# A change to a kernel

A Trainium2 kernel in raw Bass. Each change is traced through the code before it is run; then its result is given, and at the end why.

## The inputs

From the reference program:

~~~python
kernel_name = 'mk_sandwich_d1_jaxref_r8_e17496'
_drawn_inputs = setup_inputs
def setup_inputs(seed: int=0):
    np.random.seed(seed)
    _w = jnp.asarray
    def _L0_attn_setup():
        import math
        import jax, jax.numpy as jnp
        import numpy as np
        N_HEADS = 16
        D_EMBED = 128
        key = jax.random.key(seed)
        ks = jax.random.split(key, 5)
        b, l, d = (2, 256, D_EMBED)
        return {'x': jax.random.normal(ks[0], (b, l, d), dtype=jnp.float32), 'w_in': jax.random.normal(ks[1], (3 * d, d), dtype=jnp.float32) * 0.02, 'b_in': jax.random.normal(ks[2], (3 * d,), dtype=jnp.float32) * 0.02, 'w_out': jax.random.normal(ks[3], (d, d), dtype=jnp.float32) * 0.02, 'b_out': jax.random.normal(ks[4], (d,), dtype=jnp.float32) * 0.02}
    _L0_attn_in = _L0_attn_setup()
    def _L0_ffn_setup():
        import jax, jax.numpy as jnp
        import numpy as np
        E = 8
        K = 2
        D = 128
        H = 342
        B, S = (2, 256)
        def _moe_forward(x, centroid, Wg, bg, W1, b1, W2, b2):
            T = x.shape[0] * x.shape[1]
            xs = x.reshape(T, D)
            d2 = jnp.sum(xs * xs, axis=-1, keepdims=True) + jnp.sum(centroid * centroid, axis=-1)[None, :] - 2.0 * (xs @ centroid.T)
            dist = jnp.sqrt(jnp.maximum(d2, 1e-12))
            w, sel = jax.lax.top_k(dist, K)
            w = jax.nn.softmax(w.astype(jnp.float32), axis=1).astype(x.dtype)
            we = jnp.zeros((T, E), dtype=x.dtype).at[jnp.arange(T)[:, None], sel].add(w)
            out = jnp.zeros_like(xs)
            for e in range(E):
                h = jax.nn.silu(xs @ Wg[e] + bg[e]) * (xs @ W1[e] + b1[e])
                out = out + we[:, e:e + 1] * (h @ W2[e] + b2[e])
            return out.reshape(x.shape)
        key = jax.random.key(seed)
        ks = jax.random.split(key, 9)
        scale = 0.02
        return {'x': jax.random.normal(ks[0], (B, S, D), dtype=jnp.float32), 'centroid': jax.random.normal(ks[1], (E, D), dtype=jnp.float32), 'Wg': jax.random.normal(ks[2], (E, D, H), dtype=jnp.float32) * scale, 'bg': jnp.zeros((E, H), dtype=jnp.float32), 'W1': jax.random.normal(ks[3], (E, D, H), dtype=jnp.float32) * scale, 'b1': jnp.zeros((E, H), dtype=jnp.float32), 'W2': jax.random.normal(ks[4], (E, H, D), dtype=jnp.float32) * scale, 'b2': jnp.zeros((E, D), dtype=jnp.float32)}
    _L0_ffn_in = _L0_ffn_setup()
    _d = {'L0_attn_x': _L0_attn_in['x'], 'L0_attn_w_in': _L0_attn_in['w_in'], 'L0_attn_b_in': _L0_attn_in['b_in'], 'L0_attn_w_out': _L0_attn_in['w_out'], 'L0_attn_b_out': _L0_attn_in['b_out'], 'L0_ffn_centroid': _L0_ffn_in['centroid'], 'L0_ffn_Wg': _L0_ffn_in['Wg'], 'L0_ffn_bg': _L0_ffn_in['bg'], 'L0_ffn_W1': _L0_ffn_in['W1'], 'L0_ffn_b1': _L0_ffn_in['b1'], 'L0_ffn_W2': _L0_ffn_in['W2'], 'L0_ffn_b2': _L0_ffn_in['b2']}
    _x0 = _d['L0_attn_x']
    _d['L0_attn_x'] = jax.random.normal(jax.random.fold_in(jax.random.key(seed), 1), (8, 256, 128), dtype=_x0.dtype)
    del _x0
    return _d
def setup_inputs(seed=0):
    import zlib
    import numpy as np
    out = dict(_drawn_inputs(seed))
    spreads = {'L0_ffn_bg': (0.0, 0.293), 'L0_ffn_b1': (0.0, 0.282), 'L0_ffn_b2': (0.0, 0.1)}
    factors = {}
    for name, (base, spread) in spreads.items():
        noise = np.random.default_rng([zlib.crc32(name.encode()), seed]).standard_normal(out[name].shape)
        drawn = base * np.exp(spread * noise) if base else spread * noise
        out[name] = jnp.asarray(drawn.astype(out[name].dtype))
    for name, factor in factors.items():
        out[name] = (out[name] * factor).astype(out[name].dtype)
    return out
~~~

## The kernel

This version passes the check below. Parts that the changes do not touch are left out, as marked.

~~~python
import concourse.bass as bass
from concourse import mybir
from contextlib import ExitStack
def need(eng, sem, value):
    if isinstance(value, int) and value <= 0:
        return
    eng.wait_ge(sem, value)
def sandwich_layer(nc, x, w_qk, b_qk, w_v, b_v, w_o, b_o, cent, wg, bg, w1, b1, w2, b2, parts, head_rows,
                   ident_in, iota_in, out):
    fp32, fp32r, u32 = mybir.dt.float32, mybir.dt.float32r, mybir.dt.uint32
    ALU, ACT, AX = mybir.AluOpType, mybir.ActivationFunctionType, mybir.AxisListType
    NB, L, D = x.shape
    T = L // 128
    E, _, H = wg.shape
    HC = 3
    HP = H // HC
# ... lines 17 to 23 stand in the diff
    LAST = NB - 1
    ctx = ExitStack()
    with ctx:
        def sb(name, shape, dt=fp32):
            return ctx.enter_context(nc.sbuf_tensor(name, shape, dt))
        def sem(name):
            return ctx.enter_context(nc.semaphore(name))
        ident = sb("ident", [128, 128])
        iota = sb("iota", [128, T, E])
        part_sel = sb("part_sel", [128, 4])
        head_sel = sb("head_sel", [128, 4])
        wqk_sb = sb("wqk_sb", [128, QK, 128])
        bqk_raw = sb("bqk_raw", [128, QK])
# ... lines 37 to 45 left out
        w_raw = [sb(f"w_raw{i}", [128, E, H]) for i in range(2)]
        w_hi = [sb(f"w_hi{i}", [128, E, H], fp32r) for i in range(2)]
        w_lo = [sb(f"w_lo{i}", [128, E, H], fp32r) for i in range(2)]
        bg_sb = sb("bg_sb", [HP, E, HC])
        b1_sb = sb("b1_sb", [HP, E, HC])
        w2_sb = sb("w2_sb", [HP + 1, E, HC, D])
        half_pow = sb("half_pow", [128, T, E])
# ... lines 53 to 55 left out
        xnT = sb("xnT", [128, L])
        y_qk = sb("y_qk", [128, QK, L])
        y_sign = sb("y_sign", [128, QK, L], fp32r)
# ... lines 59 to 65 stand in the diff
        opt = sb("opt", [128, T, D])
        optT = sb("optT", [128, L])
        attn = sb("attn", [128, T, D])
        attn_n = sb("attn_n", [128, T, D])
        x1 = sb("x1", [128, 2, T, D])
# ... lines 71 to 78 left out
        dist_sq = sb("dist_sq", [128, T, E])
        dist = sb("dist", [128, T, E])
# ... lines 81 to 90 left out
        silu = sb("silu", [HP, 2, HC, L])
# ... lines 92 to 94 left out
        acc_n = sb("acc_n", [128, T, D])
        spare = sb("spare", [128, 1])
        out_sb = sb("out_sb", [128, 2, T, D])
        stats = {k: sb(f"stats_{k}", [128, T, 6]) for k in ("in", "attn", "mid", "moe")}
        mean_var = {k: sb(f"mean_var_{k}", [128, T, 2]) for k in ("in", "attn", "mid", "moe")}
        var_eps = {k: sb(f"var_eps_{k}", [128, T]) for k in ("in", "attn", "mid", "moe")}
        rstd = {k: sb(f"rstd_{k}", [128, T]) for k in ("in", "attn", "mid", "moe")}
        psum = ctx.enter_context(nc.psum_tensor("psum", [128, 8, 512], fp32))
# ... lines 103 to 118 stand in the diff
        cent_ps_ready = sem("cent_ps_ready")
        cent_norm_done = sem("cent_norm_done")
        w_hi_done = sem("w_hi_done")
        w_lo_done = sem("w_lo_done")
# ... lines 123 to 126 left out
        xnT_ready = sem("xnT_ready")
        qk_ps = sem("qk_ps")
        qk_read = sem("qk_read")
        sign_ready = sem("sign_ready")
        part_ready = sem("part_ready")
        q_head_ready = sem("q_head_ready")
        v_ps = sem("v_ps")
        v_ready = sem("v_ready")
        scores_ready = sem("scores_ready")
        max_ready = sem("max_ready")
        exp_done = sem("exp_done")
# ... lines 138 to 149 left out
        x2T_ready = sem("x2T_ready")
# ... lines 151 to 153 left out
        dot_read = sem("dot_read")
        dist_step = sem("dist_step")
        dist_sq_ready = sem("dist_sq_ready")
        dist_ready = sem("dist_ready")
# ... lines 158 to 161 left out
        we_step = sem("we_step")
        we_ready = sem("we_ready")
        gu_ps = sem("gu_ps")
        silu_done = sem("silu_done")
        h_ready = sem("h_ready")
        y_ps = sem("y_ps")
        y_w_ready = sem("y_w_ready")
# ... lines 169 to 175 stand in the diff
            stage(1, 1)
            with eng.Fori(1, NB // 2 - 1) as r:
                stage(2 * r, 0)
                stage(2 * r + 1, 1)
            for s in range(NB - 2, NB + 2):
                stage(s, s % 2)
        def kind(s):
            if not isinstance(s, int):
                return True, True, True
            return s < NB, 1 <= s <= NB, s >= 2
# ... lines 186 to 207 stand in the diff
                need(sp, x1_ready, b - 1)
                sp.dma_start(x_sb[:, par, :, :],
                             x[bass.ds(b, 1), :, :].rearrange("b (t p) d -> p (b t) d", p=128)).then_inc(x_in[par], 16)
# ... lines 211 to 228 stand in the diff
                for t in range(T):
                    last = nc.tensor.transpose(bank[:, t * 128:(t + 1) * 128], rows[:, t, :], ident[:, :])
                last.then_inc(done, 1)
            def project_transpose(b):
                need(pe, xn_ready, b + 1)
                transpose_rows(misc[0], xn, xnT_ps)
            def project_qk(b, i):
                pe.wait_ge(qk_read, 8 * b + 2 * (i - 1)) if i >= 2 else None
                for n in range(2):
                    last = nc.tensor.matmul(misc[(i + 1) % 2][:, n * L:(n + 1) * L], wqk_sb[:, 2 * i + n, :],
                                            xnT[:, :], start=True, stop=True)
                last.then_inc(qk_ps, 1)
            def project_v(b):
                pe.wait_ge(qk_read, 8 * b + 8)
                for t in range(T):
# ... lines 244 to 262 stand in the diff
                if e == 0:
                    pe.wait_ge(h_ready, E * b + E)
                if e % 2 == 0 and e >= 4:
                    pe.wait_ge(y_w_ready, (E // 2) * b + e // 2 - 1)
                for t in range(T):
                    for c in range(HC):
                        k = HP + (c == 0)
                        last = nc.tensor.matmul(y_bank(e // 2)[:, ((e % 2) * T + t) * D:((e % 2) * T + t + 1) * D],
                                                h_sb[0:k, e, c, t * 128:(t + 1) * 128], w2_sb[0:k, e, c, :],
                                                start=(c == 0), stop=(c == HC - 1))
# ... lines 273 to 283 stand in the diff
                for c in range(HC):
                    for m in range(2):
                        hi = w_hi[m][:, e, c * HP:(c + 1) * HP]
                        lo = w_lo[m][:, e, c * HP:(c + 1) * HP]
                        dst = bank[0:HP, (m * HC + c) * L:(m * HC + c + 1) * L]
                        nc.tensor.matmul(dst, hi, x2_hi[:, :], start=True, stop=False)
                        nc.tensor.matmul(dst, hi, x2_lo[:, :], start=False, stop=False)
                        last = nc.tensor.matmul(dst, lo, x2_hi[:, :], start=False, stop=True)
                last.then_inc(gu_ps, 1)
# ... lines 293 to 333 stand in the diff
                            pe.wait_ge(qk_read, 8 * (s + 1) + 6)
                        else:
                            pe.wait_ge(dot_read, s)
                        pe.wait_ge(opt_ready, s + 1)
                        transpose_rows(misc[1], opt, optT_ps)
                    if e == 3 and has_proj:
                        project_v(s + 1)
                    if e == 4 and has_scores:
                        pe.wait_ge(optT_ready, s + 1)
                        for t in range(T):
# ... lines 344 to 360 stand in the diff
            def evacuate_xnT(b):
                act.wait_ge(xnT_ps, b + 1)
                need(act, v_ps, b)
                nc.scalar.activation(xnT[:, :], misc[0][:, 0:L], ACT.Copy).then_inc(xnT_ready, 1)
            def evacuate_qk(b, i):
                act.wait_ge(qk_ps, 4 * b + i + 1)
                if i == 0:
                    need(act, part_ready, 2 * b)
                for n in range(2):
# ... lines 370 to 383 stand in the diff
                if e >= 2:
                    act.wait_ge(h_ready, E * b + e - 1)
# ... lines 386 to 430 stand in the diff
            def ln_stats(k, src, b):
                step, n = ln_step[k], 5
# ... lines 433 to 439 left out
                nc.vector.tensor_scalar(var_eps[k][:, :], mean_var[k][:, :, 1], EPS, None, ALU.add).then_inc(step, 1)
            def ln_scale(k, dst, src, b, done):
                dve.wait_ge(ln_rstd[k], b + 1)
                for t in range(T):
                    last = nc.vector.tensor_scalar(dst[:, t, :], src[:, t, :], mean_var[k][:, t, 0:1],
                                                   rstd[k][:, t:t + 1], ALU.subtract, ALU.mult)
                last.then_inc(done, 1)
            def norm_input_stats(b, par):
                dve.wait_ge(x_in[par], 16 * ((b - par) // 2 + 1) if isinstance(b, int) else (b - par) * 8 + 16)
                ln_stats("in", x_sb[:, par, :, :], b)
            def norm_input(b, par):
# ... lines 451 to 464 stand in the diff
            def take_v(b):
                dve.wait_ge(v_ps, b + 1)
# ... lines 467 to 478 stand in the diff
                dve.wait_ge(att_w_done, b + 1)
                dve.wait_ge(v_ready, b + 1)
                need(dve, optT_ps, b)
                nc.vector.tensor_tensor(opt[:, :, :].rearrange("p t (h d) -> p (t h) d", d=HD),
                                        v_sb[:, :, :].rearrange("p t (h d) -> p (t h) d", d=HD),
                                        att_w[:, :].unsqueeze(2).to_broadcast([128, T * NH, HD]),
                                        ALU.mult).then_inc(opt_ready, 1)
            def take_attn(b):
                dve.wait_ge(attn_ps, b + 1)
                nc.vector.tensor_tensor(attn[:, :, :], misc[1][:, 0:T * D].rearrange("p (t d) -> p t d", t=T),
                                        bo_sb[:, :].unsqueeze(1).to_broadcast([128, T, D]), ALU.add).then_inc(attn_ready, 1)
                dve.wait_ge(attn_ready, b + 1)
                ln_stats("attn", attn, b)
# ... lines 492 to 497 stand in the diff
            def norm_mid(b, par):
                need(dve, x2T_ps, b)
                ln_scale("mid", x2, x1[:, par, :, :], b, x2_ready)
                dve.wait_ge(x2_ready, b + 1)
                need(dve, dist_step, 2 * b)
                for t in range(T):
                    last = nc.vector.scalar_tensor_tensor(x2_junk[:, t, :], x2[:, t, :], 1.0, x2[:, t, :],
                                                          ALU.mult, ALU.mult, accum_out=x2_norm[:, t:t + 1])
                last.then_inc(x2_norm_done, 1)
            def split_x2(b):
                dve.wait_ge(x2T_ready, b + 1)
# ... lines 509 to 513 left out
            def square_distance(b):
                dve.wait_ge(dot_ps, b + 1)
                dve.wait_ge(x2_norm_done, b + 1)
                nc.vector.scalar_tensor_tensor(dot_d[:, :, :], misc[1][:, 0:T * E].rearrange("p (t e) -> p t e", t=T),
                                               -2.0, cent_norm[:, :, :], ALU.mult, ALU.add).then_inc(dot_read, 1)
# ... lines 519 to 523 left out
            def route(b, par):
                dve.wait_ge(dist_ready, b + 1)
                nc.vector.memset(spare[:, :], 0.0)
                for t in range(T):
                    nc.vector.max(top[:, t, :], dist[:, t, :]).then_inc(route_step, 1)
                dve.wait_ge(route_step, 6 * b + 2)
                nc.vector.tensor_tensor(delta[:, par, :], top[:, :, 1], top[:, :, 0], ALU.subtract).then_inc(delta_ready, 1)
                for t in range(T):
                    nc.vector.max_index(top_idx[:, t, :], top[:, t, :], dist[:, t, :]).then_inc(route_step, 1)
                dve.wait_ge(route_step, 6 * b + 4)
                nc.vector.tensor_copy(top_idf[:, :, :], top_idx[:, :, 0:2]).then_inc(route_step, 1)
                dve.wait_ge(route_step, 6 * b + 5)
                for k in range(2):
                    last = nc.vector.tensor_tensor(pick[:, par, k, :, :], iota[:, :, :],
                                                   top_idf[:, :, k:k + 1].to_broadcast([128, T, E]), ALU.is_equal)
                last.then_inc(route_step, 1)
            def expert_weights(b, par):
                dve.wait_ge(e_delta_ready, b + 1)
                nc.vector.tensor_scalar(den[:, :], e_delta[:, :], 1.0, None, ALU.add).then_inc(we_step, 1)
                dve.wait_ge(we_step, 4 * b + 1)
                nc.vector.reciprocal(w_top[:, 0, :], den[:, :]).then_inc(we_step, 1)
                dve.wait_ge(we_step, 4 * b + 2)
                nc.vector.tensor_tensor(w_top[:, 1, :], e_delta[:, :], w_top[:, 0, :], ALU.mult).then_inc(we_step, 1)
                dve.wait_ge(we_step, 4 * b + 3)
                dve.wait_ge(route_step, 6 * b + 6)
                for k in range(2):
                    last = nc.vector.tensor_tensor(w_pick[:, k, :, :], pick[:, par, k, :, :],
                                                   w_top[:, k, :].unsqueeze(2).to_broadcast([128, T, E]), ALU.mult)
                last.then_inc(we_step, 1)
# ... lines 553 to 562 stand in the diff
                last.then_inc(h_ready, 1)
            def weight_outputs(b, pair):
# ... lines 565 to 571 stand in the diff
                                        .to_broadcast([128, 2 * T, D]),
                                        ALU.mult).then_inc(y_w_ready, 1)
# ... lines 574 to 648 stand in the diff
            def ln_root(k, b):
                pool.wait_ge(ln_step[k], 5 * b + 5)
                nc.gpsimd.tensor_tensor(rstd[k][:, :], var_eps[k][:, :], rsqrt_pow[:, :], ALU.pow).then_inc(ln_rstd[k], 1)
# ... lines 652 to 667 stand in the diff
                        pool.wait_ge(acc_step, (E - 1) * b + 2 * pair - 1 + a)
                        nc.gpsimd.tensor_tensor(acc[:, :], acc[:, :], ya[a], ALU.add).then_inc(acc_step, 1)
            def stage(s, par):
# ... lines 671 to 692 stand in the diff
            nc.gpsimd.memset(h_sb[:, :, 0, :], 1.0).then_inc(fills, 1)
# ... lines 694 to 699 stand in the diff
def kernel(L0_attn_x, L0_attn_w_in, L0_attn_b_in, L0_attn_w_out, L0_attn_b_out, L0_ffn_centroid, L0_ffn_Wg, L0_ffn_bg,
           L0_ffn_W1, L0_ffn_b1, L0_ffn_W2, L0_ffn_b2):
# ... lines 702 to 716 left out
    iota = np.tile(np.arange(experts, dtype=np.float32), (128, 2, 1))
# ... lines 718 to 737 left out
~~~

## The check

Each version is built for the chip and then run in the instruction-level simulator with its race detector on. The run must end, and the outputs must be finite and agree with the reference within bounds. A version can fail by a data race, a semaphore race, a deadlock, NaN or inf, wrong values, a read of memory that it has not written, or a refusal by the build. The simulator fills memory that was never written with NaN and refuses most reads of bytes that still belong to an earlier tile. The race detector takes semaphore waits and drains, with what follows from them, as order. Queue order serves between TensorE's matmuls and transposes, except in the row-tile case below; on another engine it does not order a compute instruction's write after an earlier compute instruction's read, whatever the distance. It also counts as data races, when nothing orders them, two engines on one PSUM bank and 32-partition quadrant, reads included; two matmuls from different row tiles of one tiling mode into one bank and quadrant; and two Pool instructions in which different Q7 cores both read or both write the same 16 partitions, the cores being counted from each operand's start partition. A wait on an engine's compute instruction covers its earlier compute instructions. Most reads of SBUF or PSUM bytes last written under another tensor's name are refused, padding included.

## Change 1, to the kernel above

~~~diff
--- before.py
+++ after.py
@@ -17,7 +17,7 @@
     NH = 16
     HD = D // NH
     G = 4
-    SG = T * G
+    NU = NH * T // 2
     QK = 2 * G
     SCALE = float(HD) ** -0.5
     EPS = 1e-5
@@ -59,7 +59,7 @@
         qk_part = sb("qk_part", [128, QK, L], fp32r)
         q_head = sb("q_head", [128, G, 4, L], fp32r)
         v_sb = sb("v_sb", [128, T, D])
-        neg_max = sb("neg_max", [128, SG, 4])
+        neg_max = sb("neg_max", [128, NU, 2])
         row_sum = sb("row_sum", [128, T * NH])
         rec_sum = sb("rec_sum", [128, T * NH])
         att_w = sb("att_w", [128, T * NH])
@@ -103,16 +103,19 @@
         misc = [psum[:, 6, :], psum[:, 7, :]]
         def gu_bank(e):
             return psum[:, 3 * (e % 2):3 * (e % 2) + 3, :].rearrange("p a b -> p (a b)")
-        def score_bank(g):
-            return psum[:, 2 * (g % 2):2 * (g % 2) + 2, :].rearrange("p a b -> p (a b)")
+        def score_bank(u):
+            return psum[:, (0, 1, 3, 4)[u % 4], :]
         def y_bank(pair):
-            return psum[:, 4 + pair % 2, :]
+            return psum[:, 2 + 3 * (pair % 2), :]
         consts_in = sem("consts_in")
+        ident_in_sem = sem("ident_in_sem")
+        qk_w_in = sem("qk_w_in")
         proj_w_in = sem("proj_w_in")
-        moe_w_in = sem("moe_w_in")
+        w_raw_in = [sem("w_gate_in"), sem("w_up_in")]
+        moe_b_in = sem("moe_b_in")
         moe_w2_in = sem("moe_w2_in")
         x_in = [sem("x_in0"), sem("x_in1")]
-        out_sent = [sem("out_sent0"), sem("out_sent1")]
+        out_sent = sem("out_sent")
         fills = sem("fills")
         bqk_scaled = sem("bqk_scaled")
         cent_sq_done = sem("cent_sq_done")
@@ -169,7 +172,7 @@
         acc_step = sem("acc_step")
         acc_n_ready = sem("acc_n_ready")
         out_ready = sem("out_ready")
-        N_CONST, N_PROJ, N_MOE, N_W2 = 4 * 16, 7 * 16, 4 * 16, 2 * 16
+        N_CONST, N_QK, N_PROJ, N_MOE, N_W2 = 3 * 16, 2 * 16, 5 * 16, 2 * 16, 2 * 16
         block = ctx.enter_context(nc.Block())
         def stages(eng, stage):
             stage(0, 0)
@@ -186,22 +189,22 @@
         @block.sync
         def _(sp):
             sp.dma_start(x_sb[:, 0, :, :], x[0].rearrange("(t p) d -> p t d", p=128)).then_inc(x_in[0], 16)
-            sp.dma_start(ident[:, :], ident_in).then_inc(consts_in, 16)
+            sp.dma_start(ident[:, :], ident_in).then_inc(ident_in_sem, 16)
+            sp.dma_start(wqk_sb[:, :, :], w_qk).then_inc(qk_w_in, 16)
+            sp.dma_start(bqk_raw[:, :], b_qk).then_inc(qk_w_in, 16)
             sp.dma_start(part_sel[:, :], parts).then_inc(consts_in, 16)
             sp.dma_start(head_sel[:, :], head_rows).then_inc(consts_in, 16)
-            sp.dma_start(wqk_sb[:, :, :], w_qk).then_inc(proj_w_in, 16)
-            sp.dma_start(bqk_raw[:, :], b_qk).then_inc(proj_w_in, 16)
+            sp.dma_start(iota[:, :, :], iota_in).then_inc(consts_in, 16)
             sp.dma_start(wv_sb[:, :], w_v).then_inc(proj_w_in, 16)
             sp.dma_start(bv_sb[:, :], b_v).then_inc(proj_w_in, 16)
             sp.dma_start(x_sb[:, 1, :, :], x[1].rearrange("(t p) d -> p t d", p=128)).then_inc(x_in[1], 16)
             sp.dma_start(wo_sb[:, :], w_o).then_inc(proj_w_in, 16)
             sp.dma_start(bo_sb[:, :], b_o).then_inc(proj_w_in, 16)
             sp.dma_start(cent_sb[:, :], cent).then_inc(proj_w_in, 16)
-            sp.dma_start(iota[:, :, :], iota_in).then_inc(consts_in, 16)
-            sp.dma_start(w_raw[0][:, :, :], wg.rearrange("e d h -> d e h")).then_inc(moe_w_in, 16)
-            sp.dma_start(w_raw[1][:, :, :], w1.rearrange("e d h -> d e h")).then_inc(moe_w_in, 16)
-            sp.dma_start(bg_sb[:, :, :], bg).then_inc(moe_w_in, 16)
-            sp.dma_start(b1_sb[:, :, :], b1).then_inc(moe_w_in, 16)
+            sp.dma_start(w_raw[0][:, :, :], wg.rearrange("e d h -> d e h")).then_inc(w_raw_in[0], 16)
+            sp.dma_start(w_raw[1][:, :, :], w1.rearrange("e d h -> d e h")).then_inc(w_raw_in[1], 16)
+            sp.dma_start(bg_sb[:, :, :], bg).then_inc(moe_b_in, 16)
+            sp.dma_start(b1_sb[:, :, :], b1).then_inc(moe_b_in, 16)
             sp.dma_start(w2_sb[0:HP, :, :, :], w2.rearrange("e (c p) d -> p e c d", p=HP)).then_inc(moe_w2_in, 16)
             sp.dma_start(w2_sb[HP:HP + 1, :, 0, :], b2.rearrange("(a e) d -> a e d", a=1)).then_inc(moe_w2_in, 16)
             def load(b, par):
@@ -211,18 +214,18 @@
             def store(b, par):
                 need(sp, out_ready, b + 1)
                 sp.dma_start(out[bass.ds(b, 1), :, :].rearrange("b (t p) d -> p (b t) d", p=128),
-                             out_sb[:, par, :, :]).then_inc(out_sent[par], 16)
+                             out_sb[:, par, :, :]).then_inc(out_sent, 16)
             load(2, 0)
             with sp.Fori(1, NB // 2 - 1) as r:
                 load(2 * r + 1, 1)
                 store(2 * r - 2, 0)
+                sp.wait_ge(out_sent, 16 * (2 * r - 1))
                 load(2 * r + 2, 0)
                 store(2 * r - 1, 1)
             load(LAST, 1)
             for b in range(NB - 4, NB):
                 store(b, b % 2)
-            sp.wait_ge(out_sent[0], 16 * NB // 2)
-            sp.wait_ge(out_sent[1], 16 * NB // 2)
+            sp.wait_ge(out_sent, 16 * NB)
         @block.tensor
         def _(pe):
             def transpose_rows(bank, rows, done):
@@ -244,19 +247,19 @@
                     last = nc.tensor.matmul(misc[0][:, t * D:(t + 1) * D], xnT[:, t * 128:(t + 1) * 128],
                                             wv_sb[:, :], start=True, stop=True)
                 last.then_inc(v_ps, 1)
-            def scores(s, gi):
-                t, g = gi // G, gi % G
-                if gi == 0:
+            def scores(s, u):
+                t, g, half = u // (2 * G), u // 2 % G, u % 2
+                if u == 0:
                     pe.wait_ge(part_ready, 2 * s + 2)
-                if t == 0:
+                if t == 0 and half == 0:
                     pe.wait_ge(q_head_ready, G * s + g + 1)
-                if gi < 2:
-                    need(pe, h_ready, E * (s - 2) + E - 1 + gi)
+                if u < 4:
+                    need(pe, h_ready, E * (s - 2) + E - 1 + u // 2)
                 else:
-                    pe.wait_ge(exp_done, SG * s + gi - 1)
-                for j in range(4):
-                    last = nc.tensor.matmul(score_bank(gi)[:, j * L:(j + 1) * L],
-                                            q_head[:, g, j, t * 128:(t + 1) * 128], qk_part[:, G + g, :],
+                    pe.wait_ge(exp_done, NU * s + u - 3)
+                for n in range(2):
+                    last = nc.tensor.matmul(score_bank(u)[:, n * L:(n + 1) * L],
+                                            q_head[:, g, 2 * half + n, t * 128:(t + 1) * 128], qk_part[:, G + g, :],
                                             start=True, stop=True)
                 last.then_inc(scores_ready, 1)
             def second_product(b, e):
@@ -273,11 +276,12 @@
                 if e % 2:
                     last.then_inc(y_ps, 1)
             def gate_up(b, e):
+                if e < 2:
+                    pe.wait_ge(exp_done, NU * (LAST + 1) if isinstance(b, int) and b == LAST
+                               else NU * (b + 2) - 2 + 2 * e)
+                    need(pe, y_w_ready, (E // 2) * b - 1 + e)
                 if e == 0:
                     pe.wait_ge(x2_lo_ready, b + 1)
-                    pe.wait_ge(exp_done, SG * NB if isinstance(b, int) and b == LAST else SG * (b + 2))
-                elif e == 1:
-                    need(pe, y_w_ready, (E // 2) * b)
                 if e >= 2:
                     pe.wait_ge(h_ready, E * b + e - 1)
                 bank = gu_bank(e)
@@ -293,41 +297,43 @@
             def stage(s, par):
                 has_scores, has_gu, has_y = kind(s)
                 has_proj = not isinstance(s, int) or s < LAST
-                for gi in range(SG):
+                for e in range(-2, E):
                     if has_scores:
-                        scores(s, gi)
-                    if has_y:
-                        second_product(s - 2, gi)
-                    if has_gu and gi == 1:
+                        for u in (2 * e + 4, 2 * e + 5):
+                            if u < NU:
+                                scores(s, u)
+                    if has_y and e >= 0:
+                        second_product(s - 2, e)
+                    if has_gu and e == 1:
                         pe.wait_ge(x2_ready, s)
                         if has_scores:
                             pe.wait_ge(v_ready, s + 1)
                         transpose_rows(misc[0], x2, x2T_ps)
-                    if has_gu and gi == 3:
+                    if has_gu and e == 4:
                         pe.wait_ge(x2T_ready, s)
                         for t in range(T):
                             last = nc.tensor.matmul(misc[1][:, t * E:(t + 1) * E], x2T[:, t * 128:(t + 1) * 128],
                                                     cent_sb[:, :], start=True, stop=True)
                         last.then_inc(dot_ps, 1)
+                    if has_proj and e == 5:
+                        need(pe, x2T_ready, s)
+                        if isinstance(s, int) and s == 0:
+                            pe.wait_ge(v_ready, 1)
+                        project_transpose(s + 1)
+                if has_proj:
+                    need(pe, dot_read, s)
+                    pe.wait_ge(xnT_ready, s + 2)
+                    project_qk(s + 1, 0)
+                    project_qk(s + 1, 1)
                 if isinstance(s, int) and s == 1:
-                    pe.wait_ge(w_lo_done, 2)
+                    pe.wait_ge(w_lo_done, 2 * E)
                     pe.wait_ge(moe_w2_in, N_W2)
-                if has_proj:
-                    need(pe, x2T_ready, s)
-                    if isinstance(s, int) and s == 0:
-                        pe.wait_ge(v_ready, 1)
-                    project_transpose(s + 1)
                 for e in range(E):
                     if has_gu:
                         gate_up(s - 1, e)
                     if e == 0 and has_proj:
-                        pe.wait_ge(xnT_ready, s + 2)
-                        need(pe, dot_read, s)
-                        project_qk(s + 1, 0)
-                        project_qk(s + 1, 1)
+                        project_qk(s + 1, 2)
                     if e == 1 and has_proj:
-                        project_qk(s + 1, 2)
-                    if e == 2 and has_proj:
                         project_qk(s + 1, 3)
                     if e == 2 and has_scores:
                         if has_proj:
@@ -344,17 +350,17 @@
                             last = nc.tensor.matmul(misc[1][:, t * D:(t + 1) * D], optT[:, t * 128:(t + 1) * 128],
                                                     wo_sb[:, :], start=True, stop=True)
                         last.then_inc(attn_ps, 1)
-            pe.wait_ge(consts_in, N_CONST)
+            pe.wait_ge(ident_in_sem, 16)
+            project_transpose(0)
+            pe.wait_ge(xnT_ready, 1)
+            pe.wait_ge(qk_w_in, N_QK)
+            for i in range(QK // 2):
+                project_qk(0, i)
             pe.wait_ge(proj_w_in, N_PROJ)
-            project_transpose(0)
+            project_v(0)
             pe.wait_ge(cent_sq_done, 1)
             pe.wait_ge(fills, 4)
             nc.tensor.matmul(misc[1][:, 0:E], ones[:, :], cent_sq[:, :], start=True, stop=True).then_inc(cent_ps_ready, 1)
-            pe.wait_ge(xnT_ready, 1)
-            pe.wait_ge(cent_norm_done, 2)
-            for i in range(QK // 2):
-                project_qk(0, i)
-            project_v(0)
             stages(pe, stage)
         @block.scalar
         def _(act):
@@ -370,14 +376,14 @@
                     g = 2 * i + n
                     nc.scalar.activation(y_qk[:, g, :], misc[(i + 1) % 2][:, n * L:(n + 1) * L], ACT.Identity,
                                          bias=bqk_sb[:, g:g + 1], scale=SCALE if g < G else 1.0).then_inc(qk_read, 1)
-            def exps(s, gi):
-                act.wait_ge(max_ready, SG * s + gi + 1)
-                if gi == 0:
+            def exps(s, u):
+                act.wait_ge(max_ready, NU * s + u + 1)
+                if u == 0:
                     need(act, att_w_done, s)
-                for j in range(4):
-                    tile = score_bank(gi)[:, j * L:(j + 1) * L]
-                    last = nc.scalar.activation(tile, tile, ACT.Exp, bias=neg_max[:, gi, j:j + 1],
-                                                accum_out=row_sum[:, gi * 4 + j:gi * 4 + j + 1])
+                for n in range(2):
+                    tile = score_bank(u)[:, n * L:(n + 1) * L]
+                    last = nc.scalar.activation(tile, tile, ACT.Exp, bias=neg_max[:, u, n:n + 1],
+                                                accum_out=row_sum[:, 2 * u + n:2 * u + n + 1])
                 last.then_inc(exp_done, 1)
             def gate_silu(b, e):
                 act.wait_ge(gu_ps, E * b + e + 1)
@@ -386,45 +392,47 @@
                 else:
                     need(act, h_ready, E * b + e - 1)
                 for c in range(HC):
-                    last = nc.scalar.activation(silu[:, e % 2, c, :], gu_bank(e)[0:HP, c * L:(c + 1) * L], ACT.Silu,
-                                                bias=bg_sb[:, e, c:c + 1])
-                last.then_inc(silu_done, 1)
+                    nc.scalar.activation(silu[:, e % 2, c, :], gu_bank(e)[0:HP, c * L:(c + 1) * L], ACT.Silu,
+                                                bias=bg_sb[:, e, c:c + 1]).then_inc(silu_done, 1)
             def stage(s, par):
                 has_scores, has_gu, has_y = kind(s)
                 has_proj = not isinstance(s, int) or s < LAST
                 if has_y:
                     act.wait_ge(delta_ready, s - 1)
-                    need(act, we_step, 4 * (s - 2))
                     nc.scalar.activation(e_delta[:, :], delta[:, par, :], ACT.Exp).then_inc(e_delta_ready, 1)
-                for gi in range(SG):
+                for u in range(NU):
                     if has_scores:
-                        exps(s, gi)
-                    if has_gu and gi == 2:
+                        exps(s, u)
+                    if has_gu and u == 7:
                         act.wait_ge(x2T_ps, s)
                         need(act, dot_ps, s - 1)
                         need(act, x2_lo_ready, s - 1)
                         nc.scalar.activation(x2T[:, :], misc[0][:, 0:L], ACT.Copy).then_inc(x2T_ready, 1)
+                    if has_proj and u == 14:
+                        evacuate_xnT(s + 1)
+                if isinstance(s, int) and s == 1:
+                    act.wait_ge(moe_b_in, N_MOE)
+                nc.scalar.preload_act_table(ACT.Silu)
                 if has_proj:
-                    evacuate_xnT(s + 1)
+                    evacuate_qk(s + 1, 0)
+                    evacuate_qk(s + 1, 1)
                 for e in range(E):
                     if has_gu:
                         gate_silu(s - 1, e)
                     if e == 0 and has_proj:
-                        evacuate_qk(s + 1, 0)
-                        evacuate_qk(s + 1, 1)
+                        evacuate_qk(s + 1, 2)
                     if e == 1 and has_proj:
-                        evacuate_qk(s + 1, 2)
-                    if e == 2 and has_proj:
                         evacuate_qk(s + 1, 3)
                     if e == 3 and has_scores:
                         act.wait_ge(optT_ps, s + 1)
                         need(act, attn_ps, s)
                         nc.scalar.activation(optT[:, :], misc[1][:, 0:L], ACT.Copy).then_inc(optT_ready, 1)
+                if not isinstance(s, int) or s <= NB:
+                    nc.scalar.preload_act_table(ACT.Exp)
             evacuate_xnT(0)
             act.wait_ge(bqk_scaled, 2)
             for i in range(QK // 2):
                 evacuate_qk(0, i)
-            act.wait_ge(moe_w_in, N_MOE)
             stages(act, stage)
         @block.vector
         def _(dve):
@@ -451,14 +459,11 @@
                 need(dve, xnT_ps, b)
                 ln_scale("in", xn, x_sb[:, par, :, :], b, xn_ready)
             def split_qk(b, side):
-                dve.wait_ge(qk_read, 8 * b + 4 * (side + 1))
                 grp = slice(G * side, G * side + G)
                 if side:
-                    need(dve, scores_ready, SG * b)
+                    need(dve, scores_ready, NU * b)
                 else:
                     need(dve, q_head_ready, G * b)
-                nc.vector.tensor_scalar(y_sign[:, grp, :], y_qk[:, grp, :], part_sel[:, 2 * side + 1:2 * side + 2],
-                                        None, ALU.mult).then_inc(sign_ready, 1)
                 dve.wait_ge(sign_ready, 2 * b + side + 1)
                 nc.vector.scalar_tensor_tensor(qk_part[:, grp, :], y_qk[:, grp, :], part_sel[:, 2 * side:2 * side + 1],
                                                y_sign[:, grp, :].bitcast(fp32), ALU.mult, ALU.add).then_inc(part_ready, 1)
@@ -467,12 +472,12 @@
                 need(dve, opt_ready, b)
                 nc.vector.tensor_tensor(v_sb[:, :, :], misc[0][:, 0:T * D].rearrange("p (t d) -> p t d", t=T),
                                         bv_sb[:, :].unsqueeze(1).to_broadcast([128, T, D]), ALU.add).then_inc(v_ready, 1)
-            def row_max(s, gi):
-                dve.wait_ge(scores_ready, SG * s + gi + 1)
-                nc.vector.tensor_reduce(neg_max[:, gi, :], score_bank(gi).rearrange("p (j m) -> p j m", j=4),
+            def row_max(s, u):
+                dve.wait_ge(scores_ready, NU * s + u + 1)
+                nc.vector.tensor_reduce(neg_max[:, u, :], score_bank(u).rearrange("p (n m) -> p n m", n=2),
                                         AX.X, ALU.max, negate=True).then_inc(max_ready, 1)
             def weight_values(b):
-                dve.wait_ge(exp_done, SG * (b + 1))
+                dve.wait_ge(exp_done, NU * (b + 1))
                 nc.vector.reciprocal(rec_sum[:, :], row_sum[:, :]).then_inc(rec_done, 1)
                 dve.wait_ge(rec_done, b + 1)
                 nc.vector.tensor_tensor(att_w[:, :], row_sum[:, :], rec_sum[:, :], ALU.mult).then_inc(att_w_done, 1)
@@ -492,6 +497,7 @@
             def add_attn(b, par):
                 ln_scale("attn", attn_n, attn, b, attn_n_ready)
                 dve.wait_ge(attn_n_ready, b + 1)
+                need(dve, out_ready, b - 1)
                 nc.vector.tensor_tensor(x1[:, par, :, :], x_sb[:, par, :, :], attn_n[:, :, :], ALU.add).then_inc(x1_ready, 1)
                 dve.wait_ge(x1_ready, b + 1)
                 ln_stats("mid", x1[:, par, :, :], b)
@@ -553,10 +559,10 @@
                 dve.wait_ge(we_step, 4 * b + 4)
                 nc.vector.tensor_tensor(we[:, :, :].rearrange("p e t -> p t e"), w_pick[:, 0, :, :], w_pick[:, 1, :, :], ALU.add).then_inc(we_ready, 1)
             def hidden(b, e):
-                dve.wait_ge(silu_done, E * b + e + 1)
                 if e == 0:
                     need(dve, y_ps, (E // 2) * b)
                 for c in range(HC):
+                    dve.wait_ge(silu_done, (E * b + e) * HC + c + 1)
                     last = nc.vector.scalar_tensor_tensor(h_sb[0:HP, e, c, :],
                                                           gu_bank(e)[0:HP, (HC + c) * L:(HC + c + 1) * L],
                                                           b1_sb[:, e, c:c + 1], silu[:, e % 2, c, :], ALU.add, ALU.mult)
@@ -565,7 +571,8 @@
                 dve.wait_ge(y_ps, (E // 2) * b + pair + 1)
                 if pair == 0:
                     dve.wait_ge(we_ready, b + 1)
-                need(dve, acc_step, (E - 1) * b + max(2 * pair - 3, 0))
+                if pair >= 2:
+                    dve.wait_ge(acc_step, (E - 1) * b + 2 * pair - 3)
                 nc.vector.tensor_tensor(y_w[:, pair % 2, :, :, :].rearrange("p a t d -> p (a t) d"),
                                         y_bank(pair).rearrange("p (a d) -> p a d", d=D),
                                         we[:, 2 * pair:2 * pair + 2, :].rearrange("p a t -> p (a t)").unsqueeze(2)
@@ -574,75 +581,75 @@
             def finish_stats(b):
                 dve.wait_ge(acc_step, (E - 1) * (b + 1))
                 ln_stats("moe", acc[:, :].rearrange("p (t d) -> p t d", t=T), b)
-            def finish(b, par):
-                need(dve, out_sent[par], (b - par) * 8)
+            def finish_scale(b, par):
+                need(dve, out_ready, b)
                 ln_scale("moe", acc_n, acc[:, :].rearrange("p (t d) -> p t d", t=T), b, acc_n_ready)
-                dve.wait_ge(acc_n_ready, b + 1)
-                nc.vector.tensor_tensor(out_sb[:, par, :, :], x1[:, par, :, :], acc_n[:, :, :], ALU.add)\
-                    .then_inc(out_ready, 1)
             def stage(s, par):
                 has_scores, has_gu, has_y = kind(s)
                 has_proj = not isinstance(s, int) or s < LAST
-                for gi in range(SG):
+                for u in range(NU):
                     if has_scores:
-                        row_max(s, gi)
-                    if has_y and gi == 0:
+                        row_max(s, u)
+                    if isinstance(s, int) and s == 0:
+                        split_weights(u % 2, u // 2)
+                    if has_gu and u == 2:
+                        norm_mid(s - 1, 1 - par)
+                    if has_y and u == 3:
                         expert_weights(s - 2, par)
-                    if has_y and gi % 2 and gi >= 1:
-                        weight_outputs(s - 2, gi // 2)
-                    if has_gu and gi == 2:
+                    if has_proj and u == 4:
+                        norm_input_stats(s + 1, 1 - par)
+                    if has_y and u in (6, 10, 14, 15):
+                        weight_outputs(s - 2, (6, 10, 14, 15).index(u))
+                    if has_proj and u == 8:
+                        norm_input(s + 1, 1 - par)
+                    if has_gu and u == 11:
                         split_x2(s - 1)
-                    if has_gu and gi == 4:
+                    if has_gu and u == 15:
                         square_distance(s - 1)
-                    if has_proj and gi == 5:
-                        norm_input_stats(s + 1, 1 - par)
-                    if has_proj and gi == 6:
-                        norm_input(s + 1, 1 - par)
                 if has_scores:
                     weight_values(s)
-                if isinstance(s, int) and s == 0:
-                    split_weights()
+                if isinstance(s, int) and s == 1:
+                    dve.wait_ge(moe_b_in, N_MOE)
                 for e in range(E):
                     if has_gu:
                         hidden(s - 1, e)
                     if e == 0 and has_y:
                         finish_stats(s - 2)
                     if e == 1 and has_y:
-                        finish(s - 2, par)
-                    if e == 1 and has_proj:
+                        finish_scale(s - 2, par)
+                    if e == 2 and has_proj:
                         split_qk(s + 1, 0)
-                    if e == 2 and has_gu:
-                        route(s - 1, 1 - par)
                     if e == 3 and has_proj:
                         split_qk(s + 1, 1)
                     if e == 4 and has_proj:
                         take_v(s + 1)
                     if e == 5 and has_scores:
                         take_attn(s)
+                    if e == 6 and has_gu:
+                        route(s - 1, 1 - par)
                     if e == 6 and has_scores:
                         add_attn(s, par)
-                    if e == 7 and has_scores:
-                        norm_mid(s, par)
-            def split_weights():
-                dve.wait_ge(moe_w_in, N_MOE)
-                for m in range(2):
-                    nc.vector.tensor_copy(w_hi[m][:, :, :], w_raw[m][:, :, :]).then_inc(w_hi_done, 1)
-                    dve.wait_ge(w_hi_done, m + 1)
-                    nc.vector.tensor_tensor(w_lo[m][:, :, :], w_raw[m][:, :, :], w_hi[m][:, :, :].bitcast(fp32),
-                                            ALU.subtract).then_inc(w_lo_done, 1)
+            def split_weights(m, e):
+                if e == 0:
+                    dve.wait_ge(w_raw_in[m], 16)
+                nc.vector.tensor_copy(w_hi[m][:, e, :], w_raw[m][:, e, :]).then_inc(w_hi_done, 1)
+                dve.wait_ge(w_hi_done, 2 * e + m + 1)
+                nc.vector.tensor_tensor(w_lo[m][:, e, :], w_raw[m][:, e, :], w_hi[m][:, e, :].bitcast(fp32),
+                                        ALU.subtract).then_inc(w_lo_done, 1)
             norm_input_stats(0, 0)
             norm_input(0, 0)
-            dve.wait_ge(proj_w_in, N_PROJ)
-            dve.wait_ge(consts_in, N_CONST)
+            dve.wait_ge(qk_w_in, N_QK)
             nc.vector.tensor_scalar(bqk_sb[:, 0:G], bqk_raw[:, 0:G], SCALE, None, ALU.mult).then_inc(bqk_scaled, 1)
             nc.vector.tensor_copy(bqk_sb[:, G:QK], bqk_raw[:, G:QK]).then_inc(bqk_scaled, 1)
+            dve.wait_ge(proj_w_in, N_PROJ)
             nc.vector.tensor_tensor(cent_sq[:, :], cent_sb[:, :], cent_sb[:, :], ALU.mult).then_inc(cent_sq_done, 1)
+            dve.wait_ge(consts_in, N_CONST)
+            split_qk(0, 0)
+            split_qk(0, 1)
+            take_v(0)
             dve.wait_ge(cent_ps_ready, 1)
             for t in range(T):
                 nc.vector.tensor_copy(cent_norm[:, t, :], misc[1][:, 0:E]).then_inc(cent_norm_done, 1)
-            split_qk(0, 0)
-            split_qk(0, 1)
-            take_v(0)
             stages(dve, stage)
         @block.gpsimd
         def _(pool):
@@ -652,16 +659,28 @@
             def mask_heads(b, g):
                 pool.wait_ge(part_ready, 2 * b + 1)
                 if g == 0:
-                    need(pool, scores_ready, SG * b)
+                    need(pool, scores_ready, NU * b)
                 nc.gpsimd.tensor_tensor(q_head[:, g, :, :],
                                         qk_part[:, g, :].bitcast(fp32).unsqueeze(1).to_broadcast([128, 4, L]),
                                         head_sel[:, :].unsqueeze(2).to_broadcast([128, 4, L]),
                                         ALU.mult).then_inc(q_head_ready, 1)
+            def sign_qk(b, side):
+                pool.wait_ge(qk_read, 8 * b + 4 * (side + 1))
+                need(pool, part_ready, 2 * b)
+                grp = slice(G * side, G * side + G)
+                nc.gpsimd.tensor_tensor(y_sign[:, grp, :], y_qk[:, grp, :],
+                                        part_sel[:, 2 * side + 1:2 * side + 2].unsqueeze(2)
+                                        .to_broadcast([128, G, L]), ALU.mult).then_inc(sign_ready, 1)
+            def add_moe(b, par):
+                pool.wait_ge(acc_n_ready, b + 1)
+                if isinstance(b, int):
+                    need(pool, out_sent, 16 * b)
+                nc.gpsimd.tensor_tensor(out_sb[:, par, :, :], x1[:, par, :, :], acc_n[:, :, :], ALU.add)\
+                    .then_inc(out_ready, 1)
             def accumulate(b, pair):
                 pool.wait_ge(y_w_ready, (E // 2) * b + pair + 1)
                 ya = [y_w[:, pair % 2, a, :, :].rearrange("p t d -> p (t d)") for a in range(2)]
                 if pair == 0:
-                    need(pool, acc_n_ready, b)
                     nc.gpsimd.tensor_tensor(acc[:, :], ya[0], ya[1], ALU.add).then_inc(acc_step, 1)
                 else:
                     for a in range(2):
@@ -671,22 +690,32 @@
                 has_scores, has_gu, has_y = kind(s)
                 has_proj = not isinstance(s, int) or s < LAST
                 for pair in range(E // 2):
+                    if has_proj and pair == 0:
+                        ln_root("in", s + 1)
                     if has_y:
                         accumulate(s - 2, pair)
-                    if pair == 2 and has_gu:
-                        pool.wait_ge(dist_step, 2 * s)
-                        nc.gpsimd.tensor_tensor(dist[:, :, :], dist_sq[:, :, :], half_pow[:, :, :], ALU.pow)\
-                            .then_inc(dist_ready, 1)
-                    if pair == 2 and has_proj:
-                        ln_root("in", s + 1)
                 if has_y:
                     ln_root("moe", s - 2)
                 if has_proj:
-                    for g in range(G):
-                        mask_heads(s + 1, g)
+                    sign_qk(s + 1, 0)
+                if has_y:
+                    add_moe(s - 2, par)
+                if has_proj:
+                    sign_qk(s + 1, 1)
+                    mask_heads(s + 1, 0)
+                if has_gu:
+                    pool.wait_ge(dist_step, 2 * s)
+                    nc.gpsimd.tensor_tensor(dist[:, :, :], dist_sq[:, :, :], half_pow[:, :, :], ALU.pow)\
+                        .then_inc(dist_ready, 1)
                 if has_scores:
                     ln_root("attn", s)
+                if has_proj:
+                    mask_heads(s + 1, 1)
+                if has_scores:
                     ln_root("mid", s)
+                if has_proj:
+                    mask_heads(s + 1, 2)
+                    mask_heads(s + 1, 3)
             nc.gpsimd.memset(rsqrt_pow[:, :], -0.5).then_inc(fills, 1)
             nc.gpsimd.memset(half_pow[:, :, :], 0.5).then_inc(fills, 1)
             nc.gpsimd.memset(ones[:, :], 1.0).then_inc(fills, 1)
@@ -694,6 +723,8 @@
             pool.wait_ge(fills, 2)
             ln_root("in", 0)
             pool.wait_ge(consts_in, N_CONST)
+            sign_qk(0, 0)
+            sign_qk(0, 1)
             for g in range(G):
                 mask_heads(0, g)
             stages(pool, stage)
~~~

### Trace

Step 1, the diff in order.
- `SG` becomes `NU = NH*T//2` = 16. `neg_max` is [128,16,2].
- `score_bank(u)` is one bank of 0, 1, 3, 4. `y_bank` is bank 2 or 5.
- `consts_in`, `proj_w_in` and `moe_w_in` are split into more semaphores. `out_sent` becomes one semaphore.
- SP: loads reordered, and a wait on `out_sent` added in the loop.
- PE: scores come in half units, `gate_up` waits are new, transposes and `project_qk` move, and the prologue loses its `cent_norm_done` wait.
- ACT: `exps` by unit, `silu_done` once per chunk c, the `we_step` wait dropped, `preload_act_table` added.
- DVE: signs leave `split_qk`, `hidden` waits per chunk, `finish` is halved, `norm_mid`, `route`, `expert_weights` and `split_weights` move.
- Pool: gains `sign_qk` and `add_moe`, and its stage is reordered.

Step 2, constants. consts holds parts, heads, iota = 48. qk holds 2 loads = 32. proj holds wv, bv, wo, bo, cent = 80. moe_b holds 32. Every wait is for the full total, so a partial DMA count cannot satisfy one.

Step 3, `out_sent` shared by two parities. The Trainium skill warns that two DMAs in flight on one semaphore can satisfy a wait early. At r=1 the wait is 16 and only store 0 is issued. At r=2 it is 48 and exactly stores 0, 1, 2 are issued. `add_moe(4)` waits 64, and store 4 cannot be issued before `out_ready` 5, so 64 is the full total there.
In the loop `add_moe(2)` has no wait on `out_sent`. However, load 4 is issued after `sp.wait_ge(out_sent, 16)`, DVE waits for that load in stage 3, and `finish_scale(2)` follows, so `acc_n_ready` carries the order. For b=3, load 6 follows the wait for 48 and is consumed in stage 5 before `finish_scale(3)`. Ordered.

Step 4, score banks. u=12, 13 lie in banks 0, 1; u=14, 15 in 3, 4. `gate_up(b,0)` writes banks 0-2 and waits exp_done `NU*(b+2)-2`, which is u=13 of stage b+1; e=1 waits for all 16. Bank 2 last held pair 2 of batch b-1: y_w_ready 4b-1, as written; bank 5 needs 4b, as written.
In reverse, u<2 wait h_ready `E*(s-2)+7` (e=6) and u=2, 3 wait +8 (e=7). u=4 waits exp_done 1, the tenant of bank 0. At s=1 the h_ready needs vanish, but `part_ready` 4 comes from `split_qk(1,1)`, issued on DVE after `weight_values(0)` waited exp_done 16. Each score bank therefore has one user at a time.

Step 5, head index. u = 8t+2g+half, and `row_sum` column 2u+n = 16t+4g+2half+n. That agrees with `q_head[:, g, 2 * half + n, ...]`.

Step 6, `hidden` against `gate_silu`. Question: does the finer `silu_done` still keep ACT and DVE off one bank?
`gu_bank(e)` is three banks, columns 0-1535, with `dst = bank[0:HP, (m * HC + c) * L : ...]`, L=256, HC=3.
Gate chunks: c=0 at 0-255 and c=1 at 256-511 (first bank), c=2 at 512-767 (second bank).
Up chunks: c=0 at 768-1023 (second bank), c=1 at 1024-1279 and c=2 at 1280-1535 (third bank).
Hence gate c=2 and up c=0 share the second bank, on partitions 0-113.

Previously DVE waited for one `silu_done` after the last chunk, so all three ACT reads were finished. Now DVE does `dve.wait_ge(silu_done, (E * b + e) * HC + c + 1)`. For b=0, e=0, c=0 that is 1, met once ACT has finished gate chunk 0. DVE may then read `gu_bank(0)[0:HP, 768:1024]`, bank 1.
ACT meanwhile continues with chunks 1 and 2 with no wait in between, and chunk 2 reads `gu_bank(0)[0:HP, 512:768]`, also bank 1. No wait by ACT on `h_ready` lies between, and DVE's wait for value 3 comes only at c=2, after its c=0 read was issued.
So the two bank-1 reads have no order either way. The Trainium skill states that reads against reads of two engines on one bank and quadrant collide, even at disjoint columns, and the check counts this as a race. The pattern repeats in bank 4 for odd e.

Step 7, could something earlier delay DVE past silu 3? At e=0, `need(dve, y_ps, 0)` for b=0 is skipped, and the moe_b wait is a DMA. `gate_up` increments `gu_ps` once for all chunks, which orders PE only. Nothing closes it.

Step 8, remaining places. `e_delta` without `we_step`: `delta_ready` s-1 is incremented by `route` after `expert_weights(s-3)` on DVE, so it is covered. `acc` without `acc_n_ready`: Pool waited for it in the previous stage's `add_moe`. `x1` reuse has the new `out_ready` b-1.
`y_sign` reuse waits part_ready 2b, and `y_qk` reaches DVE through `sign_ready`, which Pool raises after qk_read.
The `cent_norm` read of bank 7 precedes `project_qk(1,0)`: `xn_ready` 2 is raised by later DVE work, and PE waits for it in `project_transpose(1)`.
`split_weights`: waits 2e+m+1 match u order, ending at 16 = 2E.

Step 9, circular waits. In Pool stage s, `sign_qk(s+1,1)` needs qk_read 8b+8 from ACT e=1; `mask_heads` needs DVE e=2; the dist pow needs u=15; `route` at e=6 comes after it. `ln_root("mid", s)` follows `add_attn` at e=6 and feeds `norm_mid` in stage s+1. PE e=5 needs `xn_ready` from DVE u=8, whose scores are already issued. No cycle shows. The Trainium skill does not say how `preload_act_table` is built; it touches no data buffer in the printed lines.

Step 10, weighing. One fault stands: ACT's chunk-2 gate read and DVE's chunk-0 up read share the second bank of `gu_bank(e)` with no ordering, first in stage 1 at e=0. It recurs in every expert, and both instructions sit close in time. The values themselves would otherwise be right. The forecast is a PSUM bank conflict reported as a data race.

Verdict before the run: it fails with a data race (chance of passing: 4 in 100).

### Result

The version failed with a data race.

~~~text
PsumBankConflict: PSUM bank conflict (core 0): DVE READ(psum) and the earlier Activation READ(psum) both use PSUM bank 1, partitions 0-31, and nothing orders them: the earlier instruction is Activation instruction #92 and engine DVE is only synchronized with Activation instructions through #90.
Prior Instruction I-2206 : ACT Activation out=[dt.float32@silu_set+512:[[1536, 114], [1, 256]]] in=[dt.float32@psum_set+512:[[4096, 114], [1, 256]], dt.float32@bg_sb_set+2:[[24, 114], [1, 1]], 1, 0] func=ActivationFunctionType.Silu  update:S[silu_done]++1
Current Instruction I-3136 : DVE TensorScalarPtr wait:S[silu_done]>=1 out=[dt.float32@h_sb_set:[[6144, 114], [1, 256]]] in=[dt.float32@psum_set+768:[[4096, 114], [1, 256]], dt.float32@b1_sb_set:[[24, 114], [1, 1]], dt.float32@silu_set:[[1536, 114], [1, 256]]] op0=AluOpType.add reverse0=False op1=AluOpType.mult reverse1=False apply_transpose=False is_tensor_scalar_addr=False is_scalar_tensor_tensor=True is_tensor_tensor_scan=False negate_second_output=False 
~~~

## Trying a fix

Step 6 found this fault. ACT's read at psum column 512 is its third chunk; DVE's at 768 waited only for `silu_done` 1. The message says DVE is synchronized through #90, while the bank 1 reader is #92. DVE's bank 1 read needs the third increment; bank 2 reads do not.

~~~diff
--- before.py
+++ after.py
@@ -562,5 +562,5 @@
                 if e == 0:
                     need(dve, y_ps, (E // 2) * b)
-                for c in range(HC):
+                for c in (1, 2, 0):
                     dve.wait_ge(silu_done, (E * b + e) * HC + c + 1)
                     last = nc.vector.scalar_tensor_tensor(h_sb[0:HP, e, c, :],
~~~

Chunk 1 waits for two increments and reads the third bank, where ACT never reads. Chunk 2 waits for three, so chunk 0 enters the shared bank after every gate read. Counts stay at three per expert, and `h_ready` still follows all writes. The redundant last wait is harmless. The main risk is a second fault hidden in the moved stages or the table preload; the traced waits show none, so passing is likely. Chance of passing: 80 in 100.

The patched version passed the check.

The run confirms that the reordered up reads clear the named conflict and that no second fault showed; the patched version was not run on a chip. The patch cures the fault and gives up `hidden`'s start after the first gate chunk. "bank 2 reads do not" is true of bank order alone: chunk 2 also reads `silu[:, e % 2, c, :]`, which needs the third increment. Raising only chunk 0's wait to three would also mend it.

## Why change 1 failed

The rule comes from the Trainium skill's PSUM page: two engines may not touch one bank and 32-partition quadrant unordered, reads included. Before the change, one `silu_done` after the last gate chunk, with `dve.wait_ge(silu_done, E * b + e + 1)`, protected the same layout.

A chip is exposed too: that page measured error 1004 and mostly wrong data for overlapping ScalarE and VectorE reads, even at disjoint columns. Whether these two reads overlap in time on a chip was not tested.

The trace in hindsight. The forecast was right, and step 6 decided it.

Step 7 is false in "which orders PE only": `act.wait_ge(gu_ps, E * b + e + 1)` makes ACT wait on PE's increment, so `gu_ps` orders ACT's gate reads after PE's matmuls. It still gives no order between ACT's later chunks and DVE, so the conclusion stands.

The patched version changes only the order in which `hidden` takes the chunks, and it passes. For the simulator, that bears out what steps 3, 4, 8 and 9 concluded about `out_sent`, the score banks, the dropped waits and circular waits.

To carry over. When a single completion signal is split into one per chunk so that another engine can start earlier, map every chunk to its PSUM bank and check that each chunk the consumer reads or writes shares no bank and quadrant with a chunk the producer's engine may still be reading or writing after the wait for that chunk.
